# A change to a kernel

A Trainium2 kernel in raw Bass. Each change is traced through the code before it is run; then its result is given, and at the end why.

## The inputs

From the reference program:

~~~python
kernel_name = 'mk_seq_preln_d1_jaxref_r4_8e2243'
~~~

The reference program's inputs, by name, type and shape:

~~~text
L0_attn_x: float32 [2, 2048, 256]
L0_attn_mask: int32 [4, 256]
L0_attn_Wq: float32 [256, 256]
L0_attn_bq: float32 [256]
L0_attn_Wk: float32 [256, 256]
L0_attn_bk: float32 [256]
L0_attn_Wv: float32 [256, 256]
L0_attn_bv: float32 [256]
L0_attn_Wo: float32 [256, 256]
L0_attn_bo: float32 [256]
L0_attn_embK: float32 [129, 16]
L0_attn_embV: float32 [129, 16]
L0_ffn_ln1_g: float32 [256]
L0_ffn_ln1_b: float32 [256]
L0_ffn_w_qkv: float32 [256, 768]
L0_ffn_b_qkv: float32 [768]
L0_ffn_w_o: float32 [256, 256]
L0_ffn_b_o: float32 [256]
L0_ffn_ln2_g: float32 [256]
L0_ffn_ln2_b: float32 [256]
L0_ffn_gate_w: float32 [256, 8]
L0_ffn_gate_b: float32 [8]
L0_ffn_W1: float32 [8, 256, 1024]
L0_ffn_b1: float32 [8, 1024]
L0_ffn_W2: float32 [8, 1024, 256]
L0_ffn_b2: float32 [8, 256]
~~~

## The kernel

This version passes the check below. Parts that the changes do not touch are left out, as marked.

~~~python
import numpy as np
import concourse.bass as bass
import concourse.mybir as mybir
from contextlib import ExitStack
F32 = mybir.dt.float32
BF16 = mybir.dt.bfloat16
ACT = mybir.ActivationFunctionType
ALU = mybir.AluOpType
AX = mybir.AxisListType
P = 128
D = 256
CH = D // P
NH = 16
DK = D // NH
NB = 2
S = 2048
T = NB * S
NT = S // P
MRP = 64
NE = 8
DFF = 4 * D
FC = DFF // P
G = 512
TPG = G // P
NG = T // G
# ... lines 26 to 28 left out
KR = len(Q_PART) * DK
# ... lines 30 to 32 left out
def bcast_rows(ap, n=P):
    return bass.AP(ap.tensor, ap.offset, [[0, n]] + [list(x) for x in ap.ap])
# ... lines 35 to 38 left out
    def wait(self, engine, n):
        if not isinstance(n, int) or n > 0:
            engine.wait_ge(self.h, n + self.credit)
def wait_all(engine, *waits):
    waits = [(s, n if isinstance(n, int) else engine.to_reg(n + s.credit)) for s, n in waits]
# ... lines 44 to 57 left out
def ident_and_ones(nc, ident):
    with ExitStack() as ctx:
# ... lines 60 to 63 left out
        def _(pool):
            pool.memset(ident[:, :], 0.0).then_inc(s_zero, 1)
            pool.wait_ge(s_zero, 1)
            pool.affine_select(out=ident[:, :], in_=ident[:, :], compare_op=ALU.not_equal, fill=1.0,
                               base=0, pattern=[[-1, P]], channel_multiplier=1).then_inc(s_ident, 1)
            pool.wait_ge(s_ident, 1)
def transposed_weight(nc, name, w_dram, out_sb, ident):
    with ExitStack() as ctx:
# ... lines 72 to 80 left out
        def _(pe):
            pe.wait_ge(s_load, 16)
            for a in range(CH):
                for c in range(CH):
                    last = pe.transpose(ps[:, c, a * P:(a + 1) * P], raw[:, a, c * P:(c + 1) * P], ident[:, :])
# ... lines 86 to 91 left out
def ln_proj_stage(nc, mode, src, ident, weights, cols, v_bias, dram, gain=None, save_ln=None,
                  zero_fill=None):
    two_ln = save_ln is not None
    NS = 2 if two_ln else 1
    attn = mode != "gate"
    units = cols if attn else []
    NU = len(units)
    with ExitStack() as ctx:
        def sb(name, shape, dt=F32):
            return ctx.enter_context(nc.sbuf_tensor(f"{mode}_{name}", shape, dt))
# ... lines 102 to 104 left out
        def sem(name, credit=16):
            sems.append(Sem(ctx, nc, f"{mode}_{name}", credit))
            return sems[-1]
# ... lines 108 to 115 left out
        hT = sb("hT", [P, 2, CH, G])
# ... lines 117 to 122 left out
        s_x = [sem(f"s_x{i}") for i in range(2)]
        s_stat, s_sum, s_mean, s_var, s_ve, s_sd, s_rs, s_h = (sem(n) for n in
            ("s_stat", "s_sum", "s_mean", "s_var", "s_ve", "s_sd", "s_rs", "s_h"))
        s_f = [sem(f"s_f{i}") for i in range(2)]
        s_t, s_hT, s_u, s_full, s_hi, s_r1, s_mid, s_lo, s_v, s_vo = (sem(n) for n in
            ("s_t", "s_hT", "s_u", "s_full", "s_hi", "s_r1", "s_mid", "s_lo", "s_v", "s_vo"))
        s_po = [sem(f"s_po{i}") for i in range(4)]
        s_vd = [sem(f"s_vd{i}") for i in range(2)]
        s_zero = sem("s_zero")
        if not attn:
            hT_all, gate = dram["hT_all"], dram["gate"]
            lg, s_lg, s_all = dram["logits"], sem("s_lg"), sem("s_all")
# ... lines 135 to 160 left out
        def normalise(dve, g, it, q):
            s_x[q].wait(dve, 16 * (it + 1))
            for n in range(NS):
# ... lines 164 to 168 left out
                st, mo = stats[:, q, n, :, :], moments[:, q, n, :, :]
                s_stat.wait(dve, k + TPG)
                for o, a, b, op in ((0, 1, 4, ALU.add), (1, 1, 4, ALU.subtract), (2, 2, 5, ALU.add)):
                    dve.tensor_tensor(out=mo[:, o, :], in0=st[:, :, a], in1=st[:, :, b], op=op
# ... lines 173 to 208 left out
        def _(dve):
            for _ in normalise(dve, 0, 0, 0):
                pass
            with dve.Fori(0, NG // 2) as it:
                for q in range(2):
                    g = 2 * it + q
                    ahead = normalise(dve, g + 1, it + q, 1 - q)
                    for step in range(NU + 2 if NU else 0):
                        if step < NU:
                            m, n, w = step, NU * g + step, step % 2
                            _, bias, scale, _ = units[m]
# ... lines 220 to 251 left out
                    else:
                        s_hT.wait(dve, CH * (g + 1))
                        dve.tensor_copy(hT_all[:, :, bass.ds(g * G, G)], hT[:, q, :, :]).then_inc(s_all.h, 1)
                        s_lg.wait(dve, g + 1)
                        dve.tensor_copy(lg[:, bass.ds(g * TPG, TPG), :], psU[:, 0, 0:TPG * NE].rearrange(
                            "p (j e) -> p j e", e=NE)).then_inc(s_vo.h, 1)
            s_vo.wait(dve, (2 if attn else 1) * NG)
        @blk.scalar
        def _(act):
            if two_ln:
                save_v = save_ln.rearrange("(g j p) c -> g p j c", p=P, j=TPG)
# ... lines 263 to 265 left out
            with act.Fori(0, NG // 2) as it:
                for q in range(2):
# ... lines 268 to 272 left out
                    for c in range(CH):
# ... lines 274 to 279 left out
                        dst = hT[:, q, c, :]
                        if gain is None:
                            act.activation(dst, psT[:, c, :], ACT.Copy).then_inc(s_hT.h, 1)
                        else:
                            act.activation(dst, psT[:, c, :], ACT.Identity, bias=gain[:, 1, c:c + 1],
                                           scale=gain[:, 0, c:c + 1]).then_inc(s_hT.h, 1)
                    if not NU:
                        roots(act, g + 1, 1 - q, None)
                    for step in range(NU + 2 if NU else 0):
# ... lines 289 to 299 left out
                        if 0 <= step - 2 < NU:
                            m, n = step - 2, NU * g + step - 2
                            dst, row = units[m][3]
# ... lines 303 to 321 left out
        def _(pe):
            with pe.Fori(0, NG // 2) as it:
                for q in range(2):
                    g = 2 * it + q
                    s_h.wait(pe, TPG * NS * (g + 1))
                    for c in range(CH):
                        s_hT.wait(pe, CH * (g - 1) + c + 1)
                        for j in range(TPG):
                            last = pe.transpose(psT[:, c, j * P:(j + 1) * P],
                                                h[:, q, NS - 1, j, c * P:(c + 1) * P], ident[:, :])
                        last.then_inc(s_t.h, 1)
                    s_hT.wait(pe, CH * (g + 1))
                    for m, (col, _, _, _) in enumerate(units):
                        n = NU * g + m
                        s_full.wait(pe, n - 1)
                        for c in range(CH):
                            last = pe.matmul(psU[:, m % 2, :], weights[:, c, col:col + P], hT[:, q, c, :],
                                             start=c == 0, stop=c == CH - 1)
                        last.then_inc(s_u.h, 1)
                    if attn:
                        for v in range(2):
                            s_vo.wait(pe, 2 * (g - 1) + v + 1)
                            for i in range(2):
                                for c in range(CH):
                                    j = 2 * v + i
                                    last = pe.matmul(psV[:, v, i, :], hT[:, q, c, j * P:(j + 1) * P],
                                                     weights[:, c, 2 * D:3 * D], start=c == 0, stop=c == CH - 1)
                            last.then_inc(s_v.h, 1)
                    else:
                        s_vo.wait(pe, g)
                        for j in range(TPG):
                            for c in range(CH):
                                last = pe.matmul(psU[:, 0, j * NE:(j + 1) * NE], hT[:, q, c, j * P:(j + 1) * P],
                                                 gate[:, c, :], start=c == 0, stop=c == CH - 1)
                        last.then_inc(s_lg.h, 1)
U = 4
# ... lines 358 to 361 left out
def attention_stage(nc, rel, ident, sel, qd, kd, vd, o_rows, rel_tabs=None):
# ... lines 363 to 382 left out
    place = {(k, c): n for n, (k, c, _) in enumerate(ring)}
# ... lines 384 to 398 left out
    with ExitStack() as ctx:
        def sb(name, shape, dt=F32):
            return ctx.enter_context(nc.sbuf_tensor(f"{tag}_{name}", shape, dt))
# ... lines 402 to 404 left out
        def sem(name, credit=64):
            sems.append(Sem(ctx, nc, f"{tag}_{name}", credit))
            return sems[-1]
# ... lines 408 to 410 left out
        vs = sb("vs", [P, 2, nz, 32])
        pr = sb("p", [P, NP, 2 * G])
        ot = sb("ot", [P, 2, S])
        pm = sb("pm", [P, 2, NT, 5])
        nm = sb("nm", [P, 2, NT])
        mhi = sb("mhi", [P, NT], BF16)
        mmid = sb("mmid", [P, NT], BF16)
        mres = sb("mres", [P, NT])
        mp_all = sb("mp", [P, P])
        mp = mp_all[:, 0:NM * NT].rearrange("p (m i) -> p m i", i=NT)
        mrow = sb("mrow", [NM * NT, P], BF16)
        rec = sb("rec", [P, NT])
        ob = sb("ob", [P, NT, U * DK])
        if rel:
            e_stack, ev, ev_side = rel_tabs["e_stack"], rel_tabs["ev"], rel_tabs["ev_side"]
            dr_r, dr_p = rel_tabs["dr_r"], rel_tabs["dr_p"]
            delta = sb("delta", [P, 2, NT, P])
            sw = sb("sw", [P, 2, NT, W])
            vraw = sb("vraw", [P, NT, DK])
            skp = sb("skp", [P, 2, NT, P])
        psS = ps("psS", [P, 2, 2 * G])
# ... lines 432 to 438 stand in the diff
        s_a, s_amax = sem("s_a"), sem("s_amax")
        s_m, s_mt, s_mr, s_mq = sem("s_m"), sem("s_mt"), sem("s_mr"), sem("s_mq")
        s_fl, s_cp, s_us = sem("s_fl"), sem("s_cp"), sem("s_us")
        s_ob = sem("s_ob")
        s_oev, s_fm, s_rec, s_nf = sem("s_oev"), sem("s_fm"), sem("s_rec"), sem("s_nf")
        if rel:
            s_sw, s_wm = sem("s_sw"), sem("s_wm")
            s_fa = sem("s_fa")
            s_we = sem("s_we")
            s_pw = [sem(f"s_pw{c}") for c in range(4)]
            s_pr = [sem(f"s_pr{c}") for c in range(4)]
            s_rw = [sem(f"s_rw{c}") for c in range(4)]
            s_dr = [sem(f"s_dr{c}") for c in range(4)]
        ctx.callback(clear_semaphores, nc, sems)
        blk = ctx.enter_context(nc.Block())
        def head(t):
            n = t % HEADS
            return n // NH, n % NH
        NLD = 2 * 6 if not rel else 18
        def load_stacks(sp, t, p):
            b, h = head(t)
            slot = p % U
            row = ready(sp, h * DK)
# ... lines 462 to 464 left out
            for part_of, dst, srcs in ((Q_PART, qs, [(qd, 0, S, 0)]),
                                       (K_PART, zs, [(kd[1], 64, S, 0), (kd[0], 0, S - 64, S - 64)] if rel
                                        else [(kd[0], 0, S, 0)])):
                for src, lo, hi, at in srcs:
                    for i, part in enumerate(part_of):
                        sp.dma_start(dst[i * DK:(i + 1) * DK, slot, at:at + hi - lo],
                                     src[part, bass.ds(row, DK), bass.ds(col[lo], hi - lo)]
# ... lines 472 to 493 left out
        def read_p(sp, t, p):
            for c in range(4):
# ... lines 496 to 498 left out
                for side in range(2):
                    sp.dma_start(skp[:, side, 4 * c:4 * c + 4, :], rows(dr_p, p % 2, side, 4 * c, 4)
# ... lines 501 to 528 left out
        def store_o(sp, t):
            b, h = head(t + HEADS - U)
            row, col = ready(sp, b * S), ready(sp, h * DK)
            s_nf.wait(sp, t + 1)
            sp.dma_start(o_rows[bass.ds(row, S), bass.ds(col, U * DK)].rearrange("(i q) c -> q i c", q=P),
                         ob[:, :, :]).then_inc(s_ob.h, 16)
        @blk.sync
        def _(sp):
# ... lines 537 to 554 left out
                for p in range(U):
                    t = U * it + p
                    if rel:
                        write_p(sp, t, p)
                    load_stacks(sp, t + lead, p + lead)
                    if rel:
                        read_p(sp, t, p)
                        for c in range(2):
                            trip_r(sp, t + 2, p + 2, c, At(t, place["R", c]))
                    if p == 0:
                        store_o(sp, t)
                    send_m(sp, t + 1, p + 1)
                    if rel:
                        for c in range(2, 4):
                            trip_r(sp, t + 2, p + 2, c, At(t, place["R", c]))
            for t in range(HEADS, HEADS + lead):
                s_qz[t % U].wait(sp, 16 * NLD * (t // U + 1))
            s_mq.wait(sp, 16 * (HEADS + 1))
            store_o(sp, HEADS)
            s_ob.wait(sp, 16 * (HEADS // U + 1))
            if rel:
                for c in range(4):
# ... lines 577 to 583 stand in the diff
            s_us.wait(pool, NUSE * (t - 1))
            if not rel:
                pool.tensor_copy(vs[:, p % 2, :, 0:DK], vall[:, bass.ds(b, 1), :, bass.ds(col, DK)].rearrange(
                    "p b z d -> p (b z) d")).then_inc(s_v.h, 1)
                return
            s_v.wait(pool, NV * t)
            pool.tensor_copy(vraw[:, :, :], vall[:, bass.ds(b, 1), :, bass.ds(col, DK)].rearrange(
                "p b z d -> p (b z) d")).then_inc(s_v.h, 1)
            k = 1
            for side, z0 in ((1, 0), (0, NROT + 1)):
                s_v.wait(pool, NV * t + k)
                pool.tensor_tensor(out=vs[:, p % 2, z0:z0 + NROT, 0:DK],
                                   in0=vraw[:, 0:NROT, :],
                                   in1=ev_side[:, side, 0:NROT, :], op=ALU.add).then_inc(s_v.h, 1)
                k += 1
            for side, lo in ((1, 0), (0, 64)):
                s_v.wait(pool, NV * t + k)
                pool.tensor_tensor(out=vs[lo:lo + 64, p % 2, NROT, 0:DK],
                                   in0=vraw[lo:lo + 64, NROT, :],
                                   in1=ev_side[lo:lo + 64, side, 0, :], op=ALU.add).then_inc(s_v.h, 1)
# ... lines 604 to 611 stand in the diff
                    lay_v(pool, U * it + p + 1, p + 1)
        def amax(dve, t, p, u):
            i, k = u // 4, u % 4
            bank = psA[:, u % 2, :]
            if rel and k == 1 and i > 0:
                window_max(dve, t, p, i - 1)
            s_a.wait(dve, 64 * t + u + 1)
            lo, hi = 0, G
            if rel and k == 0:
                s_dr[i // 4].wait(dve, DR(i // 4) * (t + 1))
                if i % 4 == 0:
                    c = i // 4
                    s_we.wait(dve, NT * (t - 2) + 4 * c + 4)
                    s_pw[c].wait(dve, DR(c) * (t - 1))
                    s_us.wait(dve, NUSE * (t - 2) + use_no[chunk_end[c]] + 1)
            if rel and k in (0, 3):
                side = 1 if k == 0 else 0
                at = 0 if k == 0 else G - P
                col = P if side == 0 else 0
                lo, hi = (P, G) if k == 0 else (0, G - P)
                dve.tensor_tensor(out=sw[:, p % 2, i, col:col + P], in0=bank[:, at:at + P],
                                  in1=delta[:, side, i, :], op=ALU.add).then_inc(s_sw.h, 1)
            dve.reduce_max(pm[:, p % 2, i, k:k + 1], bank[:, lo:hi], AX.X).then_inc(s_amax.h, 1)
        def f_done(eng, t):
            s_fm.wait(eng, t + 1)
# ... lines 637 to 665 left out
            s_mq.wait(dve, 16 * t)
            dve.tensor_copy(mrow[:, :], psF[0:NM * NT, 0:4, :].rearrange("p a b -> p (a b)")).then_inc(s_mr.h, 1)
        def add_rel_v(dve, t, p, c):
            s_us.wait(dve, NUSE * t + c + 1)
            half = slice(64 * (c % 2), 64 * (c % 2) + 64)
            dst = ot[half, (p - 1) % 2, c * G:(c + 1) * G]
            dve.tensor_tensor(out=dst, in0=psO[half, :], in1=dst, op=ALU.add).then_inc(s_fa.h, 1)
        def divide(dve, t, p, stores_before):
            col = (p - 1) % U * DK
            if col == 0:
                s_ob.wait(dve, 16 * stores_before)
            f_done(dve, t)
            s_nf.wait(dve, t)
            dve.reciprocal(rec[:, :], psF[:, :, DK]).then_inc(s_rec.h, 1)
            s_rec.wait(dve, t + 1)
            dve.tensor_tensor(out=ob[:, :, col:col + DK], in0=psF[:, :, 0:DK],
                              in1=rec[:, :].rearrange("p (i a) -> p i a", a=1).to_broadcast([P, NT, DK]),
                              op=ALU.mult).then_inc(s_nf.h, 1)
        @blk.vector
        def _(dve):
            dve.memset(vs[:, :, :, :], 0.0).then_inc(s_init.h, 1)
# ... lines 687 to 700 stand in the diff
            m_copy(dve, 0)
            for u in range(EARLY):
                amax(dve, 1, 1, u)
            with dve.Fori(0, HEADS // U) as it:
                for p in range(U):
                    t = U * it + p
                    for n in range(64):
                        for step in range(2):
                            if rel and n == banks_until(step):
                                add_rel_v(dve, t, p, 2 * step)
                                add_rel_v(dve, t, p, 2 * step + 1)
                        if n == banks_until(FINALS[-1]):
                            divide(dve, t, p, it + 1)
                        if n < 64 - EARLY:
                            amax(dve, t + 1, p + 1, EARLY + n)
                            continue
                        if n == 64 - EARLY:
                            m_parts(dve, t + 1, p + 1)
                        if n == 64 - EARLY + M_COPY:
                            m_copy(dve, t + 1)
                        amax(dve, t + 2, p + 2, n - (64 - EARLY))
# ... lines 722 to 728 left out
            release()
            pos = ring_static(n)
            act.activation(pr[:, pos % NP, :], psS[:, pos % 2, :], ACT.Exp if kind == "E" else ACT.Copy
                           ).then_inc(s_cp.h, 1)
        def release_ring(eng, t, n):
            m = n - NP
            tt = t
            if m < 0:
                m, tt = m + NR, t - 1
            kind, c, _ = ring[m]
            if kind == "R":
                s_rw[c].wait(eng, 32 * (tt + 2 + 1))
            else:
                s_us.wait(eng, NUSE * tt + use_no[m] + 1)
        def window_exp(act, t, p, i):
            s_m.wait(act, MS * t + 2)
            act.activation(sw[:, p % 2, i, :], sw[:, p % 2, i, :], ACT.Exp, bias=nm[:, p % 2, i:i + 1]
                           ).then_inc(s_we.h, 1)
        def evacuate_o(act, t, p, c):
            s_us.wait(act, NUSE * t + use_no[chunk_end[c]] + 1)
            f_done(act, t - 1)
# ... lines 750 to 756 stand in the diff
                for c in range(4):
                    s_rw[c].wait(act, 64)
            for n in range(2):
                copy_out(act, At(0, n), ring[n][0], lambda: None)
            with act.Fori(0, HEADS // U) as it:
                for p in range(U):
                    t = U * it + p
# ... lines 764 to 770 stand in the diff
                            evacuate_o(act, t, p, chunk_end.index(n - 2))
            if rel:
                for n in range(2, 4):
                    copy_out(act, At(HEADS, n), "F", lambda: release_ring(act, HEADS, n))
        def a_unit(pe, t, p, u):
            i, k = u // 4, u % 4
            if u == 0:
                s_qz[p % U].wait(pe, 16 * NLD * ((t - p % U) // U + 1) if isinstance(t, int)
                                 else 16 * NLD * (t.it + p // U + 1))
            tv = t if isinstance(t, int) else t.value
            s_amax.wait(pe, 64 * tv + u - 1)
            z0 = (i * P if rel else 0) + k * G
            pe.matmul(psA[:, u % 2, :], qs[0:KR, p % U, i * P:(i + 1) * P], zs[0:KR, p % U, z0:z0 + G],
                      start=True, stop=True).then_inc(s_a.h, 1)
        class Head:
            def __init__(self, it, k):
                self.it, self.value = it, U * it + k
        def m_transpose(pe, tv):
            s_m.wait(pe, MS * (tv + 1))
            s_nf.wait(pe, tv)
            pe.transpose(psF[:, 0:4, :].rearrange("p a b -> p (a b)"), mp_all[:, :], ident[:, :]
                         ).then_inc(s_mt.h, 1)
        def fill(pe, n, kind, c, j, t, it, p):
# ... lines 794 to 805 left out
            elif kind == "F":
                s_pr[c].wait(pe, 32 * t)
                for side in range(2):
                    for i in range(4):
                        last = pe.transpose(dst[:, side * G + i * P:side * G + (i + 1) * P],
                                            skp[:, side, 4 * c + i, :], ident[:, :])
                    if side == 0:
                        yield
            elif kind == "W":
                s_we.wait(pe, NT * t + 4 * c + 4)
                for side in range(2):
                    for i in range(4):
                        last = pe.transpose(dst[:, side * G + i * P:side * G + (i + 1) * P],
                                            sw[:, p % 2, 4 * c + i, (1 - side) * P:(2 - side) * P], ident[:, :])
                    if side == 0:
                        yield
            else:
                if c == 0 and j == 0:
                    s_mq.wait(pe, 16 * (t + 1))
                for e, bank in enumerate(banks(c, j)):
# ... lines 826 to 832 left out
        def use(pe, n, kind, c, j, t, p):
# ... lines 834 to 856 left out
            else:
# ... lines 858 to 861 left out
                if j == 0:
                    s_oev.wait(pe, 4 * t + c)
                nb = 14 if rel else 16
                for e, bank in enumerate(banks(c, j)):
                    m = 2 * j + e
                    for z, lo, hi in bank:
                        q = m % 4
                        last = pe.matmul(psO[32 * q:32 * q + 32, lo:hi], v[:, z, :], src[:, e * G + lo:e * G + hi],
                                         start=m < 4, stop=not rel and m >= nb - 4, tile_position=(0, 32 * q),
                                         skip_group_check=rel)
            last.then_inc(s_us.h, 1)
        def finals(pe, t, p, c):
            if c == 0:
                if rel:
                    s_fa.wait(pe, 4 * (t + 1))
                s_oev.wait(pe, 4 * t)
                s_mr.wait(pe, t + 1)
            for i in range(4 * c, 4 * c + 4):
                last = pe.matmul(psF[:, i, :], ot[:, (p - 1) % 2, i * P:(i + 1) * P], sel[:, :],
                                 start=True, stop=True)
            if c == 3:
# ... lines 883 to 889 stand in the diff
                        pass
            for u in range(64):
                a_unit(pe, 0, 0, u)
            m_transpose(pe, 0)
            for u in range(EARLY):
                a_unit(pe, 1, 1, u)
            for n in range(2):
                for _ in fill(pe, At(0, n), *ring[n], 0, None, 0):
                    pass
            with pe.Fori(0, HEADS // U) as it:
                for p in range(U):
                    t = U * it + p
                    done = 0
                    for step in range(NSTEP):
                        stops = 0
                        start, new = done, banks_until(step) - done
                        def fill_banks(upto):
                            nonlocal done
                            while done < min(start + upto, start + new):
                                ahead = 1 if done < 64 - EARLY else 2
                                a_unit(pe, Head(it, p + ahead), p + ahead, (EARLY + done) % 64)
# ... lines 911 to 932 left out
def selection(nc, ident, sel):
    with ExitStack() as ctx:
# ... lines 935 to 938 left out
        def _(dve):
            dve.reduce_sum(sel[:, :], ident[:, :].rearrange("p (j c) -> p c j", c=32), AX.X).then_inc(s_sel, 1)
            dve.wait_ge(s_sel, 1)
def rel_tables(nc, ident, emb_k, emb_v, e_stack, ev, ev_side, k_side, zero):
    with ExitStack() as ctx:
        def sb(name, shape, dt=F32):
            return ctx.enter_context(nc.sbuf_tensor("rt_" + name, shape, dt))
        ek_rows = sb("ek_rows", [P, P])
        ekt = sb("ekt", [DK, P])
        psE = ctx.enter_context(nc.psum_tensor("rt_psE", [P, P], F32))
        diff = sb("diff", [DK, W])
        rest = sb("rest", [DK, W])
        parts = sb("parts", [DK, 3, W], BF16)
        evr = sb("evr", [P, DK])
# ... lines 953 to 957 left out
        def _(sp):
            sp.wait_ge(s_ek, 1)
            sp.dma_start(ek_rows[:, 0:DK], emb_k[0:P, :]).then_inc(s_ek, 16)
            sp.dma_start(evr[:, :], emb_v[0:P, :]).then_inc(s_ld, 16)
            for side, r in ((0, 0), (1, 2 * MRP)):
                row = emb_v[r:r + 1, :]
                sp.dma_start(ev_side[:, side, :, :], bass.AP(row.tensor, row.offset, [[0, P], [0, NROT], [1, DK]])
                             ).then_inc(s_ld, 16)
                for hh in range(P // DK):
                    sp.dma_start(k_side[hh * DK:(hh + 1) * DK, side:side + 1],
                                 emb_k[r:r + 1, :].rearrange("r (d a) -> (r d) a", a=1)).then_inc(s_ld, 16)
            sp.wait_ge(s_e, 10)
            for i, part in enumerate(K_PART):
                sp.dma_start(e_stack[i * DK:(i + 1) * DK, :], parts[:, part, :]).then_inc(s_st, 16)
            sp.wait_ge(s_st, 16 * len(K_PART))
        @blk.vector
        def _(dve):
            dve.memset(ek_rows[:, DK:P], 0.0).then_inc(s_ek, 1)
# ... lines 976 to 985 left out
            then(dve.tensor_copy(ekt[:, :], psE[0:DK, :]))
            dve.wait_ge(s_ld, 16 * (3 + 2 * P // DK))
            for side in range(2):
                then(dve.tensor_scalar(diff[:, side * P:(side + 1) * P], ekt[:, :], k_side[0:DK, side:side + 1],
                                       None, ALU.subtract), wait=False)
                then(dve.tensor_tensor(out=ev[:, side, 0:DK], in0=evr[:, :], in1=ev_side[:, side, 0, :],
# ... lines 992 to 997 left out
        def _(pe):
            pe.wait_ge(s_ek, 17)
            pe.transpose(psE[:, :], ek_rows[:, :], ident[:, :]).then_inc(s_ek, 1)
def load_small(nc, name, pairs, adds=()):
    with ExitStack() as ctx:
        s_ld, s_add = sems = [ctx.enter_context(nc.semaphore(n)) for n in (name + "_ld", name + "_add")]
        ctx.callback(clear_semaphores, nc, sems)
        blk = ctx.enter_context(nc.Block())
        @blk.sync
        def _(sp):
            with nc.allow_non_contiguous_dma(reason="small vectors, once"):
                for dst, src in pairs:
                    sp.dma_start(dst, src).then_inc(s_ld, 16)
            sp.wait_ge(s_ld, 16 * len(pairs))
        @blk.vector
        def _(dve):
            if adds:
                dve.wait_ge(s_ld, 16 * len(pairs))
                for out, a, b in adds:
                    dve.tensor_tensor(out=out, in0=a, in1=b, op=ALU.add).then_inc(s_add, 1)
                dve.wait_ge(s_add, len(adds))
def out_stage(nc, tag, o_rows, wo, bo, resid, dst, ident):
    with ExitStack() as ctx:
        def sb(name, shape, dt=F32):
            return ctx.enter_context(nc.sbuf_tensor(f"{tag}_{name}", shape, dt))
        sems = []
        def sem(name, credit=32):
            sems.append(Sem(ctx, nc, f"{tag}_{name}", credit))
            return sems[-1]
# ... lines 1027 to 1029 left out
        ot = sb("ot", [P, 2, CH, G])
# ... lines 1031 to 1033 left out
        s_ld = [sem(f"s_ld{i}") for i in range(2)]
        s_st = [sem(f"s_st{i}") for i in range(2)]
        s_os = [sem(f"s_os{i}") for i in range(2)]
        s_rb, s_t, s_ot, s_y, s_yo = (sem(n) for n in ("s_rb", "s_t", "s_ot", "s_y", "s_yo"))
# ... lines 1038 to 1040 left out
        ov = o_rows.rearrange("(g j p) c -> g p j c", p=P, j=TPG)
# ... lines 1042 to 1055 left out
        def _(pool):
            with pool.Fori(0, NG // 2) as it:
                for q in range(2):
# ... lines 1059 to 1061 left out
                    pool.tensor_tensor(out=rb[:, q, :, :], in0=res[:, q, :, :],
                                       in1=bo[:, :].rearrange("p (a c) -> p a c", a=1).to_broadcast([P, TPG, D]),
                                       op=ALU.add).then_inc(s_rb.h, 1)
        @blk.tensor
        def _(pe):
            with pe.Fori(0, NG // 2) as it:
                for q in range(2):
                    g = 2 * it + q
                    s_os[q].wait(pe, 16 * (it + 1))
                    for c in range(CH):
                        s_ot.wait(pe, CH * (g - 1) + c + 1)
                        for j in range(TPG):
                            last = pe.transpose(psT[:, c, j * P:(j + 1) * P],
                                                os[:, q, j, c * P:(c + 1) * P], ident[:, :])
                        last.then_inc(s_t.h, 1)
                    s_ot.wait(pe, CH * (g + 1))
                    for v in range(2):
                        s_yo.wait(pe, 2 * (g - 1) + v + 1)
                        for i in range(2):
                            for c in range(CH):
                                j = 2 * v + i
                                last = pe.matmul(psY[:, v, i, :], ot[:, q, c, j * P:(j + 1) * P], wo[:, c, :],
# ... lines 1084 to 1086 left out
        def _(act):
            with act.Fori(0, NG // 2) as it:
                for q in range(2):
                    g = 2 * it + q
                    for c in range(CH):
# ... lines 1092 to 1094 left out
                        act.activation(ot[:, q, c, :], psT[:, c, :], ACT.Copy).then_inc(s_ot.h, 1)
# ... lines 1096 to 1111 left out
def routing(nc, lg, gb, ew, ew_t, b1_dram, b1_t, ident, x1, f2, acc):
    TT = T // P
    with ExitStack() as ctx:
        def sb(name, shape, dt=F32):
            return ctx.enter_context(nc.sbuf_tensor("ro_" + name, shape, dt))
# ... lines 1117 to 1119 left out
        number = sb("number", [P, NE])
        dif, ex, den, w = sb("dif", [P, TT]), sb("ex", [P, TT]), sb("den", [P, TT]), sb("w", [P, TT, 2])
        hot = sb("hot", [P, 2, TT, NE])
        b1r = sb("b1r", [NE * FC, P])
# ... lines 1124 to 1133 left out
        def _(sp):
            sp.dma_start(b1r[:, :], b1_dram.rearrange("e (f p) -> (e f) p", p=P)).then_inc(s_b, 16)
            xv = x1.rearrange("(g j p) c -> g p j c", p=P, j=TPG)
# ... lines 1137 to 1143 left out
        def _(pool):
            for e in range(NE):
                pool.memset(number[:, e:e + 1], float(e)).then_inc(s_n, 1)
            for g in range(NG):
                pool.wait_ge(s_in[g % 2], 32 * (g // 2 + 1))
                pool.tensor_tensor(out=acc[:, g * TPG:(g + 1) * TPG, :], in0=a_in[:, g % 2, :, :],
# ... lines 1150 to 1156 left out
        def _(dve):
            dve.tensor_tensor(out=lg[:, :, :], in0=lg[:, :, :],
                              in1=gb[:, :].rearrange("p (a e) -> p a e", a=1).to_broadcast([P, TT, NE]),
                              op=ALU.add).then_inc(s_lg, 1)
            dve.wait_ge(s_lg, 1)
            for j in range(TT):
                dve.max(out=top[:, j, :], in_=lg[:, j, :]).then_inc(s_top, 1)
            for j in range(TT):
                dve.wait_ge(s_top, j + 1)
                dve.max_index(idx[:, j, :], top[:, j, :], lg[:, j, :]).then_inc(s_i, 1)
# ... lines 1167 to 1179 left out
            dve.wait_ge(s_n, NE)
            for k in range(2):
                then(dve.tensor_tensor(out=hot[:, k, :, :], in0=number[:, :].rearrange("p (a e) -> p a e", a=1
                                       ).to_broadcast([P, TT, NE]),
                                       in1=idf[:, :, k:k + 1].to_broadcast([P, TT, NE]), op=ALU.is_equal))
                then(dve.tensor_tensor(out=hot[:, k, :, :], in0=hot[:, k, :, :],
                                       in1=w[:, :, k:k + 1].to_broadcast([P, TT, NE]), op=ALU.mult))
            then(dve.tensor_tensor(out=ew[:, :, :], in0=hot[:, 0, :, :], in1=hot[:, 1, :, :], op=ALU.add))
            dve.wait_ge(s_t, 1)
            dve.tensor_copy(b1_t[:, :], psE[:, 0:NE * FC]).then_inc(s_o, 1)
            dve.wait_ge(s_t, 2)
            dve.tensor_copy(ew_t[:, :], psE[0:NE, :]).then_inc(s_o, 1)
            dve.wait_ge(s_o, 2)
        @blk.tensor
        def _(pe):
            pe.wait_ge(s_b, 16)
            pe.transpose(psE[:, 0:NE * FC], b1r[:, :], ident[0:NE * FC, 0:NE * FC]).then_inc(s_t, 1)
            pe.wait_ge(s_v, 10)
            pe.wait_ge(s_o, 1)
            for j in range(TT):
                last = pe.transpose(psE[0:NE, j * P:(j + 1) * P], ew[:, j, :], ident[:, :])
            last.then_inc(s_t, 1)
PARTS = ((0, 0), (0, 1), (1, 0))
def moe_stage(nc, hT, ew, ew_t, w1, b1_t, w2, b2_sb, acc, out):
    TT = T // P
    F32R = mybir.dt.float32r
    NHID = 4
    with ExitStack() as ctx:
        def sb(name, shape, dt=F32):
            return ctx.enter_context(nc.sbuf_tensor("mo_" + name, shape, dt))
        sems = []
        def sem(name, credit=256):
            sems.append(Sem(ctx, nc, "mo_" + name, credit))
            return sems[-1]
        raw = [sb("w1_raw", [P, CH, DFF]), sb("w2_raw", [P, FC, D])]
        wp = [sb("w1_parts", [P, 2, 2, CH, DFF], F32R), sb("w2_parts", [P, 2, 2, FC, D], F32R)]
# ... lines 1216 to 1218 left out
        b1_now = sb("b1_now", [P, 2, FC])
        psH = ctx.enter_context(nc.psum_tensor("mo_psH", [P, 4, G], F32))
        psY = ctx.enter_context(nc.psum_tensor("mo_psY", [P, 4, G], F32))
        s_raw = [sem(f"s_raw{k}") for k in range(2)]
        s_w0, s_w1 = sem("s_w0"), sem("s_w1")
        s_hs = sem("s_hs")
        s_h, s_r, s_lo = sem("s_h"), sem("s_r"), sem("s_lo")
        s_l2 = sem("s_l2")
        s_y, s_acc, s_0, s_b, s_b1, s_out = (sem(n) for n in ("s_y", "s_acc", "s_0", "s_b", "s_b1", "s_out"))
        ctx.callback(clear_semaphores, nc, sems)
        blk = ctx.enter_context(nc.Block())
        def load_w(sp, e):
            row = ready(sp, e % NE)
            for k, src in enumerate((w1[bass.ds(row, 1), :, :].rearrange("e (c p) f -> p (e c) f", p=P),
# ... lines 1233 to 1235 left out
        def chunk_used(eng, n, f):
            if f < 0:
                n, f = n - 1, f + FC
            if f < FC - 1:
                s_l2.wait(eng, (FC - 1) * n + f + 1)
            else:
                s_y.wait(eng, TPG * (n + 1))
        @blk.sync
        def _(sp):
            give_credits(sp, sems)
            load_w(sp, 0)
            with sp.Fori(1, NE + 1) as e:
                load_w(sp, e)
            s_acc.wait(sp, TT * NE)
            sp.dma_start(out.rearrange("(j p) c -> p j c", p=P), acc[:, :, :]).then_inc(s_out.h, 16)
            s_out.wait(sp, 16)
        @blk.gpsimd
        def _(pool):
            with pool.Fori(0, NE // 2) as it:
# ... lines 1255 to 1261 left out
        def _(pe):
            for j in range(TT):
                s_b.wait(pe, j - 3)
                pe.matmul(psY[:, j % 4, 0:D], ew_t[:, j * P:(j + 1) * P], b2_sb[:, :], start=True, stop=True
                          ).then_inc(s_0.h, 1)
            s_b.wait(pe, TT)
            def first(n, q, r, f):
                s_r.wait(pe, 2 * (FC * n + f - 3))
                for c in range(CH):
                    for m, (a, b) in enumerate(PARTS):
# ... lines 1272 to 1275 left out
            def second(n, q, f):
                s_lo.wait(pe, FC * n + f + 1)
                for j in range(TPG):
                    if f == 0:
                        s_acc.wait(pe, TPG * (n - 1) + j + 1)
                    for m, (a, b) in enumerate(PARTS):
                        last = pe.matmul(psY[:, j, 0:D], hid[:, a, f % NHID, j * P:(j + 1) * P],
                                         wp[1][:, q, b, f, :], start=f == 0 and m == 0,
                                         stop=f == FC - 1 and m == len(PARTS) - 1)
                    if f == FC - 1:
                        last.then_inc(s_y.h, 1)
                if f < FC - 1:
                    last.then_inc(s_l2.h, 1)
            with pe.Fori(0, NE // 2) as it:
                for q in range(2):
                    with pe.Fori(0, NG // 2) as gg:
                        for r in range(2):
# ... lines 1293 to 1296 left out
                            for f in range(-2, FC):
                                if f + 2 < FC:
# ... lines 1299 to 1302 left out
        def _(act):
            with act.Fori(0, NE // 2) as it:
                for q in range(2):
                    with act.Fori(0, NG // 2) as gg:
                        for r in range(2):
# ... lines 1308 to 1310 left out
                            for f in range(FC):
                                u = FC * n + f
# ... lines 1313 to 1318 left out
        def split_h(dve, n, g, r):
            s_h.wait(dve, FC * (n - 1))
            src = hT[:, :, bass.ds(g * G, G)]
# ... lines 1322 to 1331 left out
        def _(dve):
            for j in range(TT):
                s_0.wait(dve, j + 1)
                dve.tensor_tensor(out=acc[:, j, :], in0=psY[:, j % 4, 0:D], in1=acc[:, j, :], op=ALU.add
# ... lines 1336 to 1339 left out
            with dve.Fori(0, NE // 2) as it:
                for q in range(2):
                    s_r.wait(dve, 2 * FC * NG * (2 * it + q - 1))
                    dve.tensor_copy(b1_now[:, q, :], b1_t[:, bass.ds((2 * it + q) * FC, FC)]).then_inc(s_b1.h, 1)
                    round_w(dve, 2 * it + q + 1, 1 - q)
                    with dve.Fori(0, NG // 2) as gg:
                        for r in range(2):
# ... lines 1347 to 1349 left out
                            for f in range(FC):
                                if f == 2:
                                    split_h(dve, n + 1, g + 1 if r == 0 else (g + 1) % NG, 1 - r)
                                s_r.wait(dve, 2 * (FC * n + f + 1))
# ... lines 1354 to 1357 left out
                            for j in range(TPG):
                                s_y.wait(dve, TPG * n + j + 1)
                                row = acc[:, bass.ds(g * TPG + j, 1), :].rearrange("p a c -> p (a c)")
                                dve.scalar_tensor_tensor(
                                    out=row, in0=psY[:, j, 0:D],
                                    scalar=ew[:, bass.ds(g * TPG + j, 1), bass.ds(e, 1)].rearrange("p a e -> p (a e)"),
                                    in1=row, op0=ALU.mult, op1=ALU.add).then_inc(s_acc.h, 1)
def program(nc, A, out):
    def dram(name, shape, dt=F32):
        return nc.dram_tensor(name, shape, dt).ap()
    q_parts, kl_parts, kr_parts = (dram(n, (3, D, T), BF16) for n in ("q_parts", "kl_parts", "kr_parts"))
    v_rows, o_rows, x1, f_rows, f2_rows = (dram(n, (T, D)) for n in
                                           ("v_rows", "o_rows", "x1_rows", "f_rows", "f2_rows"))
    tables = dram("skewed_tables", (NG, NT, P, W))
    dr_r, dr_p = (tables[4 * n:4 * n + 4].rearrange("(a b) i q r -> a b i q r", a=2) for n in range(2))
    def column(vec, c):
        return vec[c * P:(c + 1) * P].rearrange("(p a) -> p a", a=1)
    with ExitStack() as top:
        def sb(stack, name, shape, dt=F32):
            return stack.enter_context(nc.sbuf_tensor(name, shape, dt))
        ident = sb(top, "ident", [P, P])
        sel = sb(top, "sel", [P, 32])
        ident_and_ones(nc, ident)
        selection(nc, ident, sel)
        with ExitStack() as one:
            e_stack = sb(one, "e_stack", [P, W], BF16)
            ev = sb(one, "ev", [P, 2, 32])
            ev_side = sb(one, "ev_side", [P, 2, NROT, DK])
            with ExitStack() as st:
                k_side = sb(st, "k_side", [P, 2])
                zero = sb(st, "zero", [P, NT * W])
                wt = sb(st, "w_qkv_t", [P, CH, 3 * D])
                cols = sb(st, "cols", [P, 8])
                vb = sb(st, "v_bias", [P, D])
                rel_tables(nc, ident, A["attn_embK"], A["attn_embV"], e_stack, ev, ev_side, k_side, zero)
                load_small(nc, "l1", [(vb[:, :], bcast_rows(A["attn_bv"]))]
                           + [(cols[:, c:c + 1], column(A["attn_bq"], c)) for c in range(CH)]
                           + [(cols[:, 2 + c:3 + c], column(A["attn_bk"], c)) for c in range(CH)],
                           [(cols[:, 4 + 2 * s + c:5 + 2 * s + c], cols[:, 2 + c:3 + c], k_side[:, s:s + 1])
                            for s in range(2) for c in range(CH)])
                for i, n in enumerate(("Wq", "Wk", "Wv")):
                    transposed_weight(nc, n + "T", A["attn_" + n], wt[:, :, i * D:(i + 1) * D], ident)
                units = [(c * P, cols[:, c:c + 1], 1.0, (q_parts, c * P)) for c in range(CH)]
                for s, dst in ((0, kl_parts), (1, kr_parts)):
                    units += [(D + c * P, cols[:, 4 + 2 * s + c:5 + 2 * s + c], 1.0, (dst, c * P)) for c in range(CH)]
                ln_proj_stage(nc, "rel", A["attn_x"], ident, wt, units, vb, {"v": v_rows},
                              zero_fill=(zero, tables))
            attention_stage(nc, True, ident, sel, q_parts, (kl_parts, kr_parts), v_rows, o_rows,
                            {"e_stack": e_stack, "ev": ev, "ev_side": ev_side, "dr_r": dr_r, "dr_p": dr_p})
            wo = sb(one, "wo_t", [P, CH, D])
            bo = sb(one, "bo", [P, D])
            load_small(nc, "o1", [(bo[:, :], bcast_rows(A["attn_bo"]))])
            transposed_weight(nc, "WoT", A["attn_Wo"], wo, ident)
            out_stage(nc, "o1", o_rows, wo, bo, A["attn_x"], x1, ident)
        with ExitStack() as two:
            with ExitStack() as st:
                wt = sb(st, "w_qkv", [P, CH, 3 * D])
                cols = sb(st, "cols2", [P, 8])
                gain = sb(st, "gain1", [P, 2, CH])
                vb = sb(st, "v_bias2", [P, D])
                load_small(nc, "l2", [(wt[:, :, :], A["ffn_w_qkv"].rearrange("(c p) n -> p c n", p=P)),
                                      (vb[:, :], bcast_rows(A["ffn_b_qkv"][2 * D:3 * D]))]
                           + [(cols[:, c:c + 1], column(A["ffn_b_qkv"], c)) for c in range(2 * CH)]
                           + [(gain[:, k, c:c + 1], column(A[n], c)) for c in range(CH)
                              for k, n in enumerate(("ffn_ln1_g", "ffn_ln1_b"))])
                units = [(c * P, cols[:, c:c + 1], float(DK) ** -0.5, (q_parts, c * P)) for c in range(CH)]
                units += [(D + c * P, cols[:, 2 + c:3 + c], 1.0, (kl_parts, c * P)) for c in range(CH)]
                ln_proj_stage(nc, "plain", x1, ident, wt, units, vb, {"v": v_rows}, gain=gain, save_ln=f_rows)
            attention_stage(nc, False, ident, sel, q_parts, (kl_parts, None), v_rows, o_rows)
            wo = sb(two, "wo2", [P, CH, D])
            bo = sb(two, "bo2", [P, D])
            load_small(nc, "o2", [(bo[:, :], bcast_rows(A["ffn_b_o"])),
                                  (wo[:, :, :], A["ffn_w_o"].rearrange("(c p) n -> p c n", p=P))])
            out_stage(nc, "o2", o_rows, wo, bo, f_rows, f2_rows, ident)
        with ExitStack() as three:
            hT = sb(three, "hT_all", [P, CH, T])
            lg = sb(three, "gate_logits", [P, T // P, NE])
            ew = sb(three, "ew", [P, T // P, NE])
            ew_t = sb(three, "ew_t", [NE, T])
            b1_t = sb(three, "b1_t", [P, NE * FC])
            b2_sb = sb(three, "b2_sb", [NE, D])
            acc = sb(three, "acc", [P, T // P, D])
            with ExitStack() as st:
                gate = sb(st, "gate", [P, CH, NE])
                gain = sb(st, "gain2", [P, 2, CH])
                gb = sb(st, "gate_bias", [P, NE])
                load_small(nc, "l3", [(gate[:, :, :], A["ffn_gate_w"].rearrange("(c p) e -> p c e", p=P)),
                                      (gb[:, :], bcast_rows(A["ffn_gate_b"])), (b2_sb[:, :], A["ffn_b2"])]
                           + [(gain[:, k, c:c + 1], column(A[n], c)) for c in range(CH)
                              for k, n in enumerate(("ffn_ln2_g", "ffn_ln2_b"))])
                ln_proj_stage(nc, "gate", f2_rows, ident, None, [], None,
                              {"hT_all": hT, "gate": gate, "logits": lg}, gain=gain)
                routing(nc, lg, gb, ew, ew_t, A["ffn_b1"], b1_t, ident, x1, f2_rows, acc)
            moe_stage(nc, hT, ew, ew_t, A["ffn_W1"], b1_t, A["ffn_W2"], b2_sb, acc, out)
def kernel(**inputs):
    import numpy as _np
    import concourse.bacc as _bacc
    from concourse import mybir as _mybir
    from concourse.bass_utils import run_bass_kernel_spmd as _run
    nc = _bacc.Bacc("TRN2", target_bir_lowering=False, num_devices=1)
    arrays, args = {}, {}
    for name, value in inputs.items():
        if name == "L0_attn_mask":
            continue
        a = _np.ascontiguousarray(value)
        if name == "L0_attn_x":
            a = a.reshape(T, D)
        short = name[3:]
        arrays[short] = a
        args[short] = nc.dram_tensor(short, a.shape, _mybir.dt.from_np(a.dtype), kind="ExternalInput").ap()
    out = nc.dram_tensor("out", (T, D), _mybir.dt.float32, kind="ExternalOutput").ap()
    program(nc, args, out)
    r = _run(nc, [arrays], core_ids=[0])
    return r.results[0]["out"].reshape(NB, S, D)
~~~

## The check

Each version is built for the chip and then run in the instruction-level simulator with its race detector on. The run must end, and the outputs must be finite and agree with the reference within bounds. A version can fail by a data race, a semaphore race, a deadlock, NaN or inf, wrong values, a read of memory that it has not written, or a refusal by the build. The simulator fills memory that was never written with NaN and refuses most reads of bytes that still belong to an earlier tile.

## Change 1, to the kernel above

~~~diff
--- before.py
+++ after.py
@@ -432,7 +432,7 @@
         psA = ps("psA", [P, 2, G])
         psO = ps("psO", [P, G])
         psF = ps("psF", [P, NT, 32])
-        s_init = sem("s_init")
+        s_init, s_init_p = sem("s_init"), sem("s_init_p")
         s_qz = [sem(f"s_qz{i}") for i in range(U)]
         s_vall = sem("s_vall")
         s_v = sem("s_v")
@@ -577,7 +577,9 @@
                     s_dr[c].wait(sp, DR(c) * (HEADS + 2))
                     s_pr[c].wait(sp, 32 * HEADS)
         NV = 5 if rel else 1
-        NINIT = 9 if rel else 6
+        def preset(eng):
+            s_init.wait(eng, 6 if rel else 4)
+            s_init_p.wait(eng, 3 if rel else 2)
         def lay_v(pool, t, p):
             b, h = head(t)
             b, col = ready(pool, b), ready(pool, h * DK)
@@ -604,8 +606,12 @@
                 k += 1
         @blk.gpsimd
         def _(pool):
+            pool.memset(ot[:, :, :], 1.0).then_inc(s_init_p.h, 1)
+            pool.memset(ob[:, :, :], 0.0).then_inc(s_init_p.h, 1)
+            if rel:
+                pool.memset(skp[:, :, :, :], 0.0).then_inc(s_init_p.h, 1)
             s_vall.wait(pool, 16 * NB * (3 if rel else 1))
-            s_init.wait(pool, NINIT)
+            preset(pool)
             lay_v(pool, 0, 0)
             with pool.Fori(0, HEADS // U) as it:
                 for p in range(U):
@@ -687,14 +693,11 @@
             s_init.wait(dve, 1)
             dve.memset(vs[:, :, :, DK:DK + 1], 1.0).then_inc(s_init.h, 1)
             dve.memset(zs[KR:KR + NM, :, :], 1.0).then_inc(s_init.h, 1)
-            dve.memset(ot[:, :, :], 1.0).then_inc(s_init.h, 1)
-            dve.memset(ob[:, :, :], 0.0).then_inc(s_init.h, 1)
             dve.memset(mp_all[:, NM * NT:P], 0.0).then_inc(s_init.h, 1)
             if rel:
-                dve.memset(skp[:, :, :, :], 0.0).then_inc(s_init.h, 1)
                 dve.memset(delta[:, 0, 0, 0:64], 0.0).then_inc(s_init.h, 1)
                 dve.memset(delta[:, 1, NT - 1, 64:P], 0.0).then_inc(s_init.h, 1)
-            s_init.wait(dve, NINIT)
+            preset(dve)
             for u in range(64):
                 amax(dve, 0, 0, u)
             m_parts(dve, 0, 0)
@@ -750,7 +753,7 @@
             act.activation(ot[:, p % 2, c * G:(c + 1) * G], psO[:, :], ACT.Copy).then_inc(s_oev.h, 1)
         @blk.scalar
         def _(act):
-            s_init.wait(act, NINIT)
+            preset(act)
             if rel:
                 for n in range(RPRO):
                     copy_out(act, n, "R", lambda: n >= NP and s_rw[n % 4].wait(act, 32 * (n // 4)))
@@ -764,7 +767,7 @@
                     for n in range(2, NR + 2):
                         k, m = n // NR, n % NR
                         if rel and n < 10:
-                            for i in range(2 * n - 4, 2 * n - 2):
+                            for i in range(2 * (n - 2), 2 * (n - 1)):
                                 window_exp(act, t, p, i)
                         copy_out(act, At(t + k, m), ring[m][0], lambda: release_ring(act, t + k, m))
                         if n - 2 in chunk_end:
@@ -883,7 +886,7 @@
                 last.then_inc(s_fm.h, 1)
         @blk.tensor
         def _(pe):
-            s_init.wait(pe, NINIT)
+            preset(pe)
             if rel:
                 for n in range(RPRO):
                     for _ in fill(pe, n, "R", n % 4, 0, n // 4 - 2, None, n // 4 - 2):
~~~

### Trace

1. The hunks, in order.
 - Declarations: `s_init_p` is added beside `s_init`, made by `sem(...)` with credit 64, on the same `sems` list.
 - `NINIT = 9 if rel else 6` becomes `preset(eng)`, with waits of 6/4 on `s_init` and 3/2 on `s_init_p`.
 - Pool block: memsets of `ot`, `ob` and, if rel, `skp` come before the `s_vall` wait. `preset(pool)` replaces the old wait.
 - Vector block: those three memsets go, and the wait becomes `preset(dve)`.
 - Scalar block: `preset(act)`.
 - Scalar loop: the range for `window_exp` is rewritten.
 - Tensor block: `preset(pe)`.

2. Counts on `s_init`, rel. The Vector increments are: `vs` to 0.0 (1), `vs[..., DK:DK+1]` (2), `zs[KR:KR+NM]` (3), `mp_all` (4), and the two `delta` memsets (5, 6). `preset` waits for 6, which is 70 with the credit.
 Not rel: `vs`, `vs` ones, `zs` and `mp_all` make 4, and the wait is for 4.
 The old totals were 6+3 = 9 and 4+2 = 6, equal to the removed `NINIT`. No Vector increment is missing or left over.

3. Counts on `s_init_p`. In rel, `ot`, `ob` and `skp` give 3 against a wait for 3. In the other case, `ot` and `ob` give 2 against 2. The `if rel` guards on the Pool memset and in `3 if rel else 2` agree.

4. Could one increment stand in for another? Each wait in `preset` asks for the full total: 64+6 or 64+4 on one semaphore, 64+3 or 64+2 on the other. Nothing printed increments either one further, so only the complete set plus the credit meets the wait.
 The Vector engine's inner `s_init.wait(dve, 1)` is at 65, and its later increments are issued after that wait. It therefore still means the credit plus the first memset. Moving the Pool memsets to their own semaphore keeps a Pool increment from meeting this wait early, which would have been a real fault: `vs[..., DK:DK+1]` could have been overwritten by the zero fill.

5. Is the credit given to the new semaphore? `sem` appends to `sems`, and `clear_semaphores` receives that list. The attention stage's own call to `give_credits` is in lines left out. In the MoE stage the call is `give_credits(sp, sems)`, on the whole list. The new object enters the list before `ctx.callback(clear_semaphores, nc, sems)`, as all the others do.

6. Can Pool increment at block entry while the preceding stage's clear is pending? Pool formerly first incremented `s_v` here, after two waits; now it increments immediately. The Vector engine already increments `s_init` at entry with no wait. For Pool itself, `routing` begins with `pool.memset(number[:, e:e + 1], float(e)).then_inc(s_n, 1)` directly after a projection stage whose semaphores are cleared. The stage boundary thus already has to hold Pool back from both the clear and reused SBUF. The bodies of `clear_semaphores` and the block exit are not printed, but this use shows that the boundary covers Pool.

7. Who touches `ot`? The Scalar `evacuate_o` writes `ot[:, p % 2, ...]`, after `preset(act)`. The Vector `add_rel_v` reads and writes it, after `preset(dve)`. The Tensor `finals` reads `ot[:, (p - 1) % 2, ...]`, after `preset(pe)`.
 First trip, t=0, p=0: `finals` reads slot 3 % 2... written out, (0-1) % 2 = 1. No head has filled slot 1, so it holds 1.0 from Pool, ordered by `s_init_p` at 67. In rel, `add_rel_v` adds into the same slot 1 first, and that is ordered as well. Division by the ones column stays finite as before. For a middle trip such as t=5 and the last, t=HEADS-1, the writes and reads follow `s_oev`, `s_fa` and `s_fm`, which are unchanged.

8. Who touches `ob`? `divide` at p=0 writes columns (0-1) % 4 * 16 = 48 to 63, after `preset(dve)`. `store_o(sp, 0)` reads all 64 columns, 0 to 47 of them still Pool's zeros. The sync queue has no `preset` of its own. Its printed wait is `s_nf.wait(sp, t + 1)`, met by the Vector multiply of t=0, and that Vector instruction follows the wait on all of Pool's memsets. The chain Pool to Vector to SP closes the read for both modes.

9. Who touches `skp`, rel only? The `F` fill on Tensor for t=0 does `s_pr[c].wait(pe, 32 * t)`, whose n=0 is not waited for with an int and is only the credit otherwise. It reads the zero fill, and `preset(pe)` is what orders that.
 The question is the DMA write in `read_p(sp, 0, 0)`: could it land before Pool's memset? The immediate waits at lines 496 to 498 are left out. In the loop `write_p(sp, t, p)` precedes it, and the table data it stores comes from `sw` after `window_exp`, a Scalar instruction behind `preset(act)`. The slot is also still read by the t=0 `F` units, behind `preset(pe)`. Any correct wait for either the data or the slot leads back to an engine that has passed `preset`. Formerly the same chain carried the Vector memset; now it carries Pool's, because all four compute engines wait on both semaphores.

10. Who touches `vs`, `zs`, `delta` and `mp_all`? Their memsets remain on Vector. Pool's `lay_v` writes `vs` after `preset(pool)`, which includes `s_init` at 6 or 4, so the zero and ones fills have completed. `a_unit` reads the ones rows of `zs` after `preset(pe)`.

11. Engine legality and neighbours. `ot`, `ob` and `skp` are fp32 SBUF tensors from `sb(...)`, and a Pool memset into SBUF is an ordinary operation; the Trainium skill's GPSIMD engine reference lists `memset` among its operations and forbids only PSUM. Its warning that consecutive Pool instructions are no barrier between cores matters if a later Pool instruction read these buffers. `lay_v` uses `vall`, `vraw`, `ev_side` and `vs` only, and Pool waits for all three memsets anyway. The three memsets write disjoint tensors. Shared-port contention with Vector delays an instruction and does not alter data.

12. Deadlock? Pool memsets wait for nothing. Vector waits for Pool's 3 and its own 6, while Pool waits for `s_vall`, its own 3 and Vector's 6. Vector's six memsets precede its `preset`, and Pool's three precede both Pool waits. `s_vall` is not printed as depending on Pool. No cycle forms.

13. Is `NINIT` used elsewhere? The four printed uses, on Pool, Vector, Scalar and Tensor, are all replaced. It was assigned below the printed sync block, so a use there is improbable; a literal `s_init` count in the omitted sync lines cannot be seen.

14. `window_exp` range: old `range(2 * n - 4, 2 * n - 2)`, new `range(2 * (n - 2), 2 * (n - 1))`. For n=2 both give 0, 1; n=5 gives 6, 7; n=9 gives 14, 15. They are identical. Resources grow by one semaphore and no bytes.

15. Weighing. Counts match in both modes, every compute engine waits on both semaphores, and the rewritten range is equal. The riskiest new access is the Pool memset of `ob` against the `store_o` DMA, closed by `s_nf.wait(sp, t + 1)` behind `preset(dve)`; the `skp` DMA is next, with part of its wait unprinted. The forecast is that the version passes.

Verdict before the run: it passes the check (chance of passing: 95 in 100).

### Result

The version passed the check.

## Why change 1 passed

A near version failed with a semaphore race:

~~~text
SemaphoreRace: DVE (I-2451) waits for semaphore $148 ra_s_init >= 65, which can be met by Pool (I-2250) (incremented it to 1), SP (I-1299) (incremented it to 65) and also by Pool (I-2250) (incremented it to 1), SP (I-1299) (incremented it to 65), Pool (I-2251) (incremented it to 66), Pool (I-2252) (incremented it to 68): on hardware the wait may pass after either.
~~~

From that version to this one (the hunks that bear on the fault; 2 others are left out):

~~~diff
--- before.py
+++ after.py
@@ -433,5 +433,5 @@
         psO = ps("psO", [P, G])
         psF = ps("psF", [P, NT, 32])
-        s_init = sem("s_init")
+        s_init, s_init_p = sem("s_init"), sem("s_init_p")
         s_qz = [sem(f"s_qz{i}") for i in range(U)]
         s_vall = sem("s_vall")
@@ -578,5 +578,7 @@
                     s_pr[c].wait(sp, 32 * HEADS)
         NV = 5 if rel else 1
-        NINIT = 9 if rel else 6
+        def preset(eng):
+            s_init.wait(eng, 6 if rel else 4)
+            s_init_p.wait(eng, 3 if rel else 2)
         def lay_v(pool, t, p):
             b, h = head(t)
@@ -605,10 +607,10 @@
         @blk.gpsimd
         def _(pool):
-            pool.memset(ot[:, :, :], 1.0).then_inc(s_init.h, 1)
-            pool.memset(ob[:, :, :], 0.0).then_inc(s_init.h, 1)
+            pool.memset(ot[:, :, :], 1.0).then_inc(s_init_p.h, 1)
+            pool.memset(ob[:, :, :], 0.0).then_inc(s_init_p.h, 1)
             if rel:
-                pool.memset(skp[:, :, :, :], 0.0).then_inc(s_init.h, 1)
+                pool.memset(skp[:, :, :, :], 0.0).then_inc(s_init_p.h, 1)
             s_vall.wait(pool, 16 * NB * (3 if rel else 1))
-            s_init.wait(pool, NINIT)
+            preset(pool)
             lay_v(pool, 0, 0)
             with pool.Fori(0, HEADS // U) as it:
@@ -696,5 +698,5 @@
                 dve.memset(delta[:, 0, 0, 0:64], 0.0).then_inc(s_init.h, 1)
                 dve.memset(delta[:, 1, NT - 1, 64:P], 0.0).then_inc(s_init.h, 1)
-            s_init.wait(dve, NINIT)
+            preset(dve)
             for u in range(64):
                 amax(dve, 0, 0, u)
@@ -752,5 +754,5 @@
         @blk.scalar
         def _(act):
-            s_init.wait(act, NINIT)
+            preset(act)
             if rel:
                 for n in range(RPRO):
@@ -885,5 +887,5 @@
         @blk.tensor
         def _(pe):
-            s_init.wait(pe, NINIT)
+            preset(pe)
             if rel:
                 for n in range(RPRO):
~~~

The delicate place is the Vector pair `dve.memset(vs[:, :, :, :], 0.0).then_inc(s_init.h, 1)` and `s_init.wait(dve, 1)`, which precedes the ones written to `vs[:, :, :, DK:DK + 1]`. With a credit of 64 the wait is for 65. It must mean that the zero fill is complete.

In the near version Pool's memsets of `ot`, `ob` and `skp` also incremented `s_init`. The message shows Pool (I-2250) raising it to 1 and the SP credit to 65, so the wait passes on a Pool memset alone. The second list adds Pool increments to 66 and 68; the missing 67 is likely Vector's own. The rule comes from the message: a wait must not be one that an increment it does not count can help to meet in place of one that it counts, and such an increment is safe when it is ordered after the wait or after the increments that the wait counts.

Here Pool does `pool.memset(ot[:, :, :], 1.0).then_inc(s_init_p.h, 1)`, so only Vector feeds `s_init` besides the credit, and 65 can come only from the zero fill. `preset` then asks for full totals: 6 and 3 with rel, 4 and 2 without, equal to the printed memsets. All four compute engines call it. Before the change every one of these memsets was on Vector, which protected the same wait. `ob` reaches its DMA behind `preset(dve)` through `s_nf.wait(sp, t + 1)`.

On a chip. No chip run of this version is shown, and a pass in the simulator leaves that open.

The trace in hindsight. The forecast was right. Step 4 decided it, naming the inner wait at 65 and what a Pool increment on `s_init` would have done; the near run confirms that.

Step 10 is false in "`a_unit` reads the ones rows of `zs`": its matmul reads `zs[0:KR, p % U, z0:z0 + G]`, while the ones are in `zs[KR:KR + NM, :, :]`. Their reader is not printed there.

Steps 5, 6, 9 and 13 rested partly on left-out lines: the credits, the stage boundary, the waits around `write_p` and `read_p`, and other uses of `NINIT`. The pass settles these for the simulator only.

To carry over. When initial memsets move to a second engine, check any intermediate wait on their shared semaphore: it must not be reachable by the other engine's increments, unless these are ordered after the wait or after the increments that it counts. Separate semaphores, each waited for at its full count, keep it unambiguous.
